# A change to a kernel

A Trainium2 kernel in raw Bass. Each change is traced through the code before it is run; then its result is given, and at the end why.

## The inputs

The reference program's inputs, by name, type and shape:

~~~text
x: float32 [4, 512, 256]
ctx_1024: float32 [4, 512, 256]
g_xattn: float32 [2]
g_ffn: float32 [2]
L0_xattn_W_q: float32 [256, 256]
L0_xattn_W_k: float32 [256, 256]
L0_xattn_W_v: float32 [256, 256]
L0_xattn_W_o: float32 [256, 256]
L0_ffn_scores: float32 [1024, 8]
L0_ffn_expert_weights: float32 [1024, 2]
L0_ffn_expert_indices: int32 [1024, 2]
L0_ffn_w1: float32 [8, 256, 1024]
L0_ffn_w2: float32 [8, 1024, 256]
L0_ffn_bias: float32 [256]
L1_xattn_Wq: float32 [256, 256]
L1_xattn_bq: float32 [256]
L1_xattn_Wk: float32 [256, 256]
L1_xattn_bk: float32 [256]
L1_xattn_Wv: float32 [256, 256]
L1_xattn_bv: float32 [256]
L1_xattn_Wo: float32 [256, 256]
L1_xattn_bo: float32 [256]
L1_ffn_w_gate: float32 [768, 256]
L1_ffn_w_up: float32 [768, 256]
L1_ffn_w_down: float32 [256, 768]
~~~

## The kernel

This version passes the check below. Parts that the changes do not touch are left out, as marked.

~~~python
from contextlib import ExitStack
import numpy as np
import concourse.bass as bass
from concourse import mybir
F32 = mybir.dt.float32
F32R = mybir.dt.float32r
BF16 = mybir.dt.bfloat16
I32 = mybir.dt.int32
I16 = mybir.dt.int16
U16 = mybir.dt.uint16
U32 = mybir.dt.uint32
ALU = mybir.AluOpType
ACT = mybir.ActivationFunctionType
AX = mybir.AxisListType
P = 128
D = 256
KC = D // P
B, S = 4, 512
NT = B * S // P
TB = S // P
H, DK = 16, 16
G = 4
# ... lines 23 to 29 left out
QF = 768
QC = QF // P
# ... lines 32 to 41 left out
PIECES = QC * 2
BANKS = QC * B
SIGS = 2
# ... lines 45 to 48 left out
def build_program(nc, io, out):
    with ExitStack() as ctx:
        def sb(name, shape, dt=F32):
            return ctx.enter_context(nc.sbuf_tensor(name, shape, dt))
        def sem(name):
            return ctx.enter_context(nc.semaphore(name))
        PS = ctx.enter_context(nc.psum_tensor("PS", [P, 8, 512], F32))
        with nc.sbuf_tensor("BIG", [P, 32768], F32) as BIG, nc.sbuf_tensor("KSt", [P, 4 * G * S], BF16) as KSt, \
                nc.sbuf_tensor("Pt", [P, 4096], F32) as Pt, nc.sbuf_tensor("VS", [P, NG, TB, G, DK + 1], F32) as VS, \
                nc.sbuf_tensor("OT", [P, 2, S], F32) as OT, nc.sbuf_tensor("TT", [P, 2, D], F32) as TT, \
                nc.sbuf_tensor("WO", [P, KC, D], F32) as WO:
            pass
        WG = sb("WG", [P, 2, 2, KC, QF], F32R)
        sb("over_weights", [P, 32768 - 4 * KC * QF])
        XH = sb("XH", [P, KC, B * S], F32R)
        XL = sb("XL", [P, KC, B * S], F32R)
        late = sb("late", [P, QC * D + 1024 * SIGS])
        X = sb("X", [P, NT, D])
        identf = sb("identf", [P, P])
        identb = sb("identb", [P, P], BF16)
        upper = sb("upper", [P, P])
        ones = sb("ones", [P, P])
        gates = sb("gates", [P, 4])
        tg = sb("tg", [P, 4])
        bias_row = sb("bias_row", [P, D])
        stats = sb("stats", [P, NT, 6])
        mv = sb("mv", [P, NT, 2])
        ve = sb("ve", [P, NT])
        sd = sb("sd", [P, NT])
# ... lines 78 to 97 left out
        before = sb("before", [P, ROUTED, E])
# ... lines 99 to 113 left out
        ws = sb("ws", [P, 3, 3, QC * D // BLOCK])
# ... lines 115 to 118 left out
        W1 = BIG[:, 0:E * KC * FF]
        W2 = BIG[:, E * KC * FF:2 * E * KC * FF]
        QS = BIG[:, 28672:32768].bitcast(BF16).rearrange("p (g h t) -> p g h t", g=NG, h=G)
        KS = KSt[:, :].rearrange("p (g h t) -> p g h t", g=NG, h=G)
        OALL = BIG[:, 24576:28672].rearrange("p (i n) -> p i n", i=NT)
        at = 0
        CT = BIG[:, at:at + 4096].rearrange("p (c t) -> p c t", c=KC); at += 4096
        XNT = BIG[:, at:at + 1024].rearrange("p (c t) -> p c t", c=KC); at += 1024
        PT = BIG[:, at:at + 3072].bitcast(BF16).rearrange("p (j r t) -> p j r t", j=4, r=PARTS); at += 3072
        VBS = BIG[:, at:at + B * TB * H * (DK + 1)].rearrange("p (b t h d) -> p b t h d", b=B, t=TB, h=H); at += B * TB * H * (DK + 1)
        VB_ONES = VBS.rearrange("p b t h d -> p (b t h) d")[:, :, DK:DK + 1]
        RB = BIG[:, at:at + 1024].rearrange("p (j t) -> p j t", j=2); at += 1024
        AW = BIG[:, at:at + 1536].rearrange("p (c n) -> p c n", c=3 * KC); at += 1536
        assert at <= E * KC * FF
        assert E * KC * FF <= 24576 - 3 * QC * D
# ... lines 134 to 136 left out
        XF = BIG[:, 6144:6144 + NT * D].rearrange("p (i n) -> p i n", i=NT)
# ... lines 138 to 218 left out
        xst_ready = sem("xst_ready")
        w1_staged = sem("w1_staged")
        h_done = sem("h_done")
        gelu_done = sem("gelu_done")
        y_done = sem("y_done")
        ys_ready = sem("ys_ready")
        ys_out = [sem(f"ys_out{q}") for q in range(2)]
        gathered = [sem(f"gathered{i}") for i in range(ROUTED)]
        combined = sem("combined")
# ... lines 228 to 234 stand in the diff
        nx_turned = sem("nx_turned")
        nxt_ready = sem("nxt_ready")
# ... lines 237 to 244 stand in the diff
        scales = sem("scales")
        q_magic = sem("q_magic")
        w_scales = sem("w_scales")
        qw_step = sem("qw_step")
        up_int = sem("up_int")
        sig_round = sem("sig_round")
        gate_scaled = sem("gate_scaled")
        o_scaled = sem("o_scaled")
        sig_done = sem("sig_done")
# ... lines 254 to 258 left out
        def moe_buffers():
            return dict(
                xs=k32[:, 0:512].rearrange("p (q n) -> p q n", q=2),
                xst=k32[:, 512:1024].rearrange("p (q n) -> p q n", q=2),
                ys=k32[:, 1024:1536].rearrange("p (q n) -> p q n", q=2),
                w1=Pt[:, :].rearrange("p (q c n) -> p q c n", q=2, c=KC),
                ht=[OT[:, :, :].rearrange("p q t -> p (q t)").rearrange("p (c n) -> p c n", c=FC),
                    VS[:, :, :, :, :].rearrange("p g t h d -> p (g t h d)")[:, 0:FF].rearrange("p (c n) -> p c n", c=FC)],
                got=BIG[:, 24576:28672].rearrange("p (k i n) -> p k i n", k=TOPK, i=ROUTED),
            )
# ... lines 269 to 279 stand in the diff
            )
        def quant_weight(k):
            w = Q["raw"][:, k * QC * D:(k + 1) * QC * D]
            return w, w.rearrange("p (b n) -> p b n", n=BLOCK), QC * D // BLOCK
        M = moe_buffers()
        Q = quant_buffers()
        def bank(i, k=1):
            return PS[:, i:i + k, :].rearrange("p a b -> p (a b)")
        ST = [bank(0, 2), bank(2, 2)]
        PV = bank(6)
        RING = [bank(4), bank(5), bank(7)]
# ... lines 291 to 311 left out
        def qk_bank(c):
            return bank(2 + c)
# ... lines 314 to 327 left out
        def wait(eng, s, value):
            if not isinstance(value, int) or value > 0:
                eng.wait_ge(s, value)
# ... lines 331 to 335 left out
        def over_tiles(eng, body, last=3):
# ... lines 337 to 342 left out
        def piece(ap, i):
            p, c = divmod(2 * i, QC)
            b = ORDER[1][p]
            return ap[:, c:c + 2, b * S:(b + 1) * S]
        def gate_piece(i):
            return piece(Q["gate"], i - 1) if i else gcol[:, 0:1]
        def sig_piece(i):
            return halves(Q["sig"][:, i % SIGS, :]) if i else gcol[:, 1:2]
        def halves(ap):
            return ap.rearrange("p (a n) -> p a n", a=2)
        def whole_piece(i):
            return halves(Q["whole"][:, i % WHOLES, :]) if i else gcol_int[:, 0:1]
        def steps_piece(i):
            return halves(Q["steps"][:, i % STEPS, :]) if i else gcol_steps[:, 0:1]
        def up_piece(i):
            return halves(Q["up"][:, i, :])
        def ups_piece(i):
            return halves(Q["ups"][:, i % UPS, :])
        def pair_banks(j):
# ... lines 362 to 368 stand in the diff
                return range(i - 1, i) if i > 0 else ()
            return range(i - 2, i - 1) if PAIRS_SOON + 1 < i <= PIECES else ()
        GATE_PARTS = PIECES + 1
        def gate_part(t):
            if t < PIECES - 1:
                return piece(Q["gate"], t), pair_banks(t), 2 * t + 2
            half = t - PIECES + 1
# ... lines 376 to 381 stand in the diff
        def tokens(i):
            return Q["gate"][:, :, i * P:(i + 1) * P]
        ORDER = [[0, 1, 2, 3], [2, 3, 0, 1]]
        FFN_A, FFN_B = range(0, 10), range(10, NT)
        FFN_PARTS = {"ffn_a": FFN_A, "ffn_b": FFN_B}
        ACT_B = range(13, NT)
        def x_tiles(some):
            return [x_tile(1, i) for i in some]
        def x_tile(layer, i):
# ... lines 391 to 417 left out
        def _(sp):
# ... lines 419 to 517 left out
            def load_quantised():
                raw = Q["raw"]
                sp.dma_start(raw[:, 0:QC * D].rearrange("p (c n) -> p c n", c=QC),
                             io["w_gate"].rearrange("(c p) n -> p c n", p=P)).then_inc(qw_in, 16)
                sp.dma_start(raw[:, QC * D:2 * QC * D].rearrange("p (c n) -> p c n", c=QC),
                             io["w_up"].rearrange("(c p) n -> p c n", p=P)).then_inc(qw_in, 16)
                sp.dma_start(raw[:, 2 * QC * D:].rearrange("p (c n) -> p c n", c=KC),
# ... lines 525 to 614 left out
        def _(gp):
# ... lines 616 to 637 left out
            def low_part(layer, kind, p, c):
                gp.wait_ge(mid_done, made(layer, kind, p, c) + 1)
                gp.tensor_tensor(part_of(kind, p, c, 2), RB[:, c, :], part_of(kind, p, c, 1), ALU.subtract).then_inc(lo_done, 1)
# ... lines 641 to 677 left out
            def split_max(n, g):
# ... lines 679 to 681 left out
                wait(gp, max_turned, s)
                gp.tensor_tensor(MP[:, :, 0, :], MX[:, q, :, :], zero, ALU.subtract).then_inc(max_link, 1)
                gp.wait_ge(max_link, 3 * s + 1)
                gp.tensor_tensor(MD[:, :, :], MX[:, q, :, :], MP[:, :, 0, :], ALU.subtract).then_inc(max_link, 1)
                gp.wait_ge(max_link, 3 * s + 2)
                gp.tensor_tensor(MP[:, :, 1, :], MD[:, :, :], zero, ALU.subtract).then_inc(max_link, 1)
                gp.wait_ge(max_link, 3 * s + 3)
                gp.tensor_tensor(MP[:, :, 2, :], MD[:, :, :], MP[:, :, 1, :], ALU.subtract).then_inc(max_parts, 1)
# ... lines 690 to 764 left out
            def quantise(k):
# ... lines 766 to 768 left out
                factor = ws[:, k, 2, 0:nb].unsqueeze(2).to_broadcast([P, nb, BLOCK])
                scale = ws[:, k, 1, 0:nb].unsqueeze(2).to_broadcast([P, nb, BLOCK])
                gp.tensor_tensor(wb, wb, factor, ALU.mult).then_inc(qw_step, 1)
                for first, op0, second, op1 in ((MAGIC, ALU.add, 1.0, ALU.mult),
                                                (MAGIC + 7.0, ALU.min, MAGIC - 8.0, ALU.max),
                                                (-MAGIC, ALU.add, 1.0, ALU.mult)):
                    steps += 1
                    gp.wait_ge(qw_step, steps)
                    gp.tensor_scalar(w, w, first, second, op0, op1).then_inc(qw_step, 1)
# ... lines 778 to 789 stand in the diff
                    ap = Q["xt"][:, c, b * S:(b + 1) * S]
                    gp.wait_ge(nx_ready, KC * p + c + 1)
                    gp.tensor_scalar(ap, ap, -MAGIC, 1.0, ALU.add, ALU.mult).then_inc(x_whole, 1)
                    gp.wait_ge(x_whole, KC * (p - 1) + c + 1)
                    gp.tensor_tensor(XL[:, c, b * S:(b + 1) * S], ap, XH[:, c, b * S:(b + 1) * S].bitcast(F32),
# ... lines 795 to 807 stand in the diff
            load_weight(act, 0, 2, awv_in)
            load_context(act, 0, 1)
            load_weight(act, 0, 0, awq_in)
            load_context(act, 0, 2)
            load_context(act, 0, 3)
            act.wait_ge(gp_consts, 4)
            act.activation(table[:, :], zrow[:, 0:1], ACT.Sqrt)
            def norm(name):
                act.wait_ge(ln_var, NORM_NO[name] + 1)
                cols = norm_cols(name)
                act.activation(sd[:, cols], ve[:, cols], ACT.Sqrt).then_inc(ln_sd, 1)
            def high_part(layer, kind, p, c):
                act.wait_ge(qk_done, made(layer, kind, p, c) + 1)
                wait(act, part_out[slot(kind, p, c)], landed(layer, kind, p))
# ... lines 822 to 824 left out
                else:
                    act.activation(part_of(kind, p, c, 0), qk_bank(c), ACT.Copy).then_inc(hi_done, 1)
            def middle_part(layer, kind, p, c):
                act.wait_ge(r_done, made(layer, kind, p, c) + 1)
                act.activation(part_of(kind, p, c, 1), RB[:, c, :], ACT.Copy).then_inc(mid_done, 1)
# ... lines 830 to 834 left out
            def copy_xnt(layer, p, c):
# ... lines 836 to 838 left out
                act.activation(XNT[:, c, :], bank(c), ACT.Copy).then_inc(xnt_evac, 1)
# ... lines 840 to 844 left out
            def take_half(layer, p, half):
                act.wait_ge(v_done, 2 * (B * layer + p) + half + 1)
                act.activation(value_rows(p)[:, 2 * half:2 * half + 2, :, 0:DK].rearrange("p t h d -> p (t h) d"),
                               bank(6).rearrange("p (t d) -> p t d", d=DK), ACT.Copy).then_inc(v_taken, 1)
# ... lines 849 to 960 left out
            def copy_out(s, q):
                act.wait_ge(pv_done, 4 * (s + 1))
                wait(act, ot_turned, s - 1)
                act.activation(OT[:, q, :], PV, ACT.Copy).then_inc(ot_ready, 1)
            def copy_max(n, g, turned):
                act.wait_ge(max_turned, NG * n + g + 1)
                wait(act, max_rows[(g + 2) % NG], 16 * (n + g // 2))
                act.activation(MR[:, g % 2, :], turned[0:PARTS * G, 0:S // 2].bitcast(BF16),
                               ACT.Copy).then_inc(max_copied, 1)
# ... lines 970 to 972 left out
            def attention(layer):
                def batch(n, first, last):
                    for g in range(NG):
                        s = NG * n + g
                        for kc in range(TB):
                            u = 4 * s + kc
                            for half in range(2):
                                act.wait_ge(st_done, 2 * u + half + 1)
                                wait(act, pv_done, u - 1)
                                act.activation(PP[:, 2 * (kc % 2) + half, :, :].rearrange("p h t -> p (h t)"),
                                               ST[half], ACT.Exp, scale=DK ** -0.5).then_inc(exp_done, 1)
                            if kc == 0 and not (first and g == 0):
                                copy_out(s - 1, (g + 1) % 2)
                            if kc == 1 and not (last and g == NG - 1):
                                copy_max(n + (g + 1) // NG, (g + 1) % NG, LAST_MAX if last and g == 2 else TURNED_MAX)
                                load_max_rows(n + (g + 1) // NG, (g + 1) % NG)
                            if last and g >= 2:
# ... lines 990 to 998 stand in the diff
                wait(act, out_done, t - 1)
                act.activation(TT[:, i % 2, :], bank(source)[:, 0:D], ACT.Copy).then_inc(on_evac, 1)
            def write_norm(some):
                for i in some:
                    t = x_tile(1, i)
                    act.activation(XF[:, t, :], X[:, t, :], ACT.Identity, scale=rstd[:, i:i + 1],
                                   bias=shift[:, i:i + 1]).then_inc(xf_act, 1)
# ... lines 1006 to 1013 stand in the diff
                    if layer and i == W0_AT + 2:
                        act.activation(table[:, :], zrow[:, 0:1], ACT.Sqrt)
            prep_first()
            attention(0)
            tail(0)
            def expert_tile(m, q, t):
                if t is None or t + 1 < SLOT_TILES:
                    gelu(m, q, 1, t)
                act.wait_ge(y_done, 2 * m + q + 1)
                act.activation(M["ys"][:, q, :], bank(4 + q)[:, 0:D], ACT.Copy).then_inc(ys_ready, 1)
            def gelu(m, q, ahead, t):
                nq = (q + ahead) % 2
                for half in range(2):
                    act.wait_ge(h_done, 2 * (2 * m + q + ahead) + half + 1)
                    act.activation(M["ht"][nq][:, 4 * half:4 * half + 4, :].rearrange("p c n -> p (c n)"),
                                   bank(2 * nq + half), ACT.Gelu).then_inc(gelu_done, 1)
# ... lines 1030 to 1042 left out
            def copy_nx(p):
                b = ORDER[1][p]
                for c in range(KC):
                    act.wait_ge(nx_turned, KC * p + c + 1)
                    act.activation(Q["xt"][:, c, b * S:(b + 1) * S], bank(p % 2 * 2 + c), ACT.Copy).then_inc(nxt_ready, 1)
# ... lines 1048 to 1057 left out
            for p in range(B):
                b = ORDER[1][p]
                for c in range(KC):
                    ap = Q["xt"][:, c, b * S:(b + 1) * S]
                    act.activation(ap, ap, ACT.Identity, scale=sc[:, F_X:F_X + 1],
                                   bias=magic[:, 0:1]).then_inc(q_magic, 1)
            def copy_gates(some):
                for t in some:
                    to, source, made_by = gate_part(t)
                    act.wait_ge(ug_done, made_by)
# ... lines 1068 to 1079 stand in the diff
            def scale_up(i):
                act.wait_ge(scales, 4)
                wait(act, prod_done, PIECES + 1 + i - UPS + 1 if i >= UPS else 0)
                act.activation(ups_piece(i), up_piece(i) if i < PIECES - 1 else pair_banks(i), ACT.Copy,
                               scale=sc[:, F_U:F_U + 1]).then_inc(up_int, 1)
            act.wait_ge(scales, 2)
            for i in range(PIECES + 2):
                if i <= PIECES:
                    wait(act, prod_done, i - WHOLES + 1)
                    act.activation(whole_piece(i), gate_piece(i), ACT.Copy, scale=sc[:, F_G:F_G + 1]).then_inc(gate_int, 1)
                if i > 0:
                    act.wait_ge(gate_int, i)
                    wait(act, sig_round, i - SIGS)
                    act.activation(sig_piece(i - 1), whole_piece(i - 1), ACT.Sigmoid,
                                   scale=sc[:, S_G:S_G + 1]).then_inc(sig_done, 1)
                for j in pairs_at(i):
                    copy_pair(j)
            act.wait_ge(scales, 3)
            for i in range(PIECES):
                wait(act, prod_done, PIECES + 1 + i - WHOLES + 1 if i >= WHOLES else 0)
# ... lines 1100 to 1105 stand in the diff
                act.activation(token_part(i, 0), tokens(i), ACT.Copy, scale=sc[:, F_O:F_O + 1]).then_inc(o_high, 1)
                act.activation(tokens(i), tokens(i), ACT.Identity, scale=sc[:, F_O:F_O + 1],
                               bias=magic[:, 0:1]).then_inc(o_scaled, 1)
        @block.vector
        def _(dve):
            def route_slots():
                dve.wait_ge(idx_in, 16)
                link(dve, dve.tensor_copy(idxf[:, :, :], idx[:, :, :]))
                for e in range(E):
# ... lines 1115 to 1122 left out
            def route_places():
                dve.wait_ge(tile_sums, ROUTED + 4 + E)
                link(dve, dve.tensor_tensor(rt[2][:, :], upto[:, :], rt[1][:, :], ALU.subtract))
# ... lines 1126 to 1179 left out
            def moe_writes(name):
                for i in NORM_TILES[name]:
                    dve.tensor_scalar(XN_MOE[:, i, :], X[:, i, :], mv[:, i, 0:1], rstd[:, i:i + 1],
                                      ALU.subtract, ALU.mult).then_inc(xn_ready, 1)
# ... lines 1184 to 1195 left out
            def norm_write(to, tile, i):
                return dve.tensor_scalar(to[:, tile, :], X[:, tile, :], mv[:, i, 0:1], rstd[:, i:i + 1],
                                         ALU.subtract, ALU.mult)
            def rest_of(layer, kind, p, c):
                at = made(layer, kind, p, c)
                dve.wait_ge(hi_done, at + 1)
                wait(dve, lo_done, at - 1)
                if layer:
                    dve.scalar_tensor_tensor(RB[:, c, :], qk_bank(c), bias_of(kind, c),
                                             part_of(kind, p, c, 0), ALU.add, ALU.subtract).then_inc(r_done, 1)
                else:
                    dve.tensor_tensor(RB[:, c, :], qk_bank(c), part_of(kind, p, c, 0),
                                      ALU.subtract).then_inc(r_done, 1)
# ... lines 1209 to 1211 left out
            def low_part(layer, kind, p, c):
                dve.wait_ge(mid_done, made(layer, kind, p, c) + 1)
                dve.tensor_tensor(part_of(kind, p, c, 2), RB[:, c, :], part_of(kind, p, c, 1),
                                  ALU.subtract).then_inc(lo_done, 1)
# ... lines 1216 to 1226 left out
            def norm_writes(name, layer, p, tiles):
                for i in tiles:
                    dve.tensor_scalar(normed(layer, p + (i - tiles[0]) // TB)[:, (i - tiles[0]) % TB, :], X[:, i, :],
                                      mv[:, i, 0:1], rstd[:, i:i + 1], ALU.subtract, ALU.mult).then_inc(xn_ready, 1)
# ... lines 1231 to 1325 left out
            def maxima(n, g, some):
                wait(dve, max_parts, NG * n + g - 1)
# ... lines 1328 to 1331 left out
            def normalise(s, n, g, turned):
# ... lines 1333 to 1336 left out
                to = BIG[:, bass.ds(24576 + n * (TB * D), TB * D)].rearrange("p (t n) -> p t n", t=TB)
                dve.tensor_tensor(to[:, :, g * G * DK:(g + 1) * G * DK].rearrange("p t (h d) -> p t h d", h=G),
# ... lines 1339 to 1402 left out
            def update(layer, i, source):
# ... lines 1404 to 1407 left out
                dve.scalar_tensor_tensor(X[:, tile, :], bank(source)[:, 0:D], tg[:, layer:layer + 1], X[:, tile, :],
# ... lines 1409 to 1415 left out
            def stage_w1(m, q, ahead):
                t = 2 * m + q + ahead
                p = (q + ahead) % 2
                wait(dve, h_done, 2 * t - 2)
# ... lines 1420 to 1430 left out
            def slots_turned(m, q, ahead):
                dve.wait_ge(xs_turned, 2 * m + q + ahead + 1)
                dve.tensor_copy(M["xst"][:, (q + ahead) % 2, :],
                                bank(6 + (q + ahead) % 2)[:, 0:D]).then_inc(xst_ready, 1)
# ... lines 1435 to 1457 left out
                link(dve, dve.scalar_tensor_tensor(X[:, i, :], y0, ewt[:, i, 0:1], X[:, i, :], ALU.mult, ALU.add))
                dve.scalar_tensor_tensor(X[:, i, :], y1, ewt[:, i, 1:2], X[:, i, :],
                                         ALU.mult, ALU.add).then_inc(combined, 1)
            prep_second()
            attention(1)
            def col_abs_max(column, first, count):
                return dve.tensor_reduce(cmx[:, column:column + 1],
                                         XF[:, first:first + count, :].rearrange("p i n -> p (i n)"), AX.X, ALU.max,
                                         apply_absolute_value=True)
# ... lines 1467 to 1472 stand in the diff
            late_stats(range(6, 8))
            update_late(8)
            update_late(9)
            dve.wait_ge(x_upd, NT + 10)
            link(dve, late_stats(range(8, 10)))
            root_begin("ffn_a")
            update_late(10)
# ... lines 1480 to 1492 stand in the diff
            norm_var("ffn_b")
            dve.wait_ge(xf_act, 6)
            col_abs_max(0, 8, 6)
            link(dve, norm_rstd("ffn_b"))
            norm_shift("ffn_b")
            for i in range(FFN_B[0], ACT_B[0]):
                norm_write(XF, x_tile(1, i), i).then_inc(xf_dve, 1)
            dve.wait_ge(xf_act, len(FFN_A))
            col_abs_max(1, 14, 2)
# ... lines 1502 to 1506 left out
            spread_max(0, 7)
            link(dve, dve.tensor_scalar(sc[:, S_X:S_X + 1], sc[:, A_MAX:A_MAX + 1], 1.0 / QMAX, TINY, ALU.mult, ALU.max))
            dve.reciprocal(sc[:, F_X:F_X + 1], sc[:, S_X:S_X + 1]).then_inc(scales, 1)
            for p in range(B):
                b = ORDER[1][p]
                for c in range(KC):
                    dve.wait_ge(q_magic, KC * p + c + 1)
                    ap, high = Q["xt"][:, c, b * S:(b + 1) * S], XH[:, c, b * S:(b + 1) * S]
                    dve.tensor_scalar(high, ap, MAGIC, None, ALU.subtract).then_inc(nx_ready, 1)
                    if p == 0:
                        dve.wait_ge(nx_ready, c + 1)
                        dve.scalar_tensor_tensor(XL[:, c, b * S:(b + 1) * S], ap, MAGIC, high.bitcast(F32),
                                                 ALU.subtract, ALU.subtract).then_inc(x_low, 1)
# ... lines 1520 to 1522 left out
            def next_scale(col, unit, s_, f_):
                link(dve, dve.tensor_tensor(sc[:, T0:T0 + 1], sc[:, A_MAX + col:A_MAX + col + 1], unit, ALU.mult))
                link(dve, dve.tensor_scalar(sc[:, s_:s_ + 1], sc[:, T0:T0 + 1], 1.0 / QMAX, TINY, ALU.mult, ALU.max))
                link(dve, dve.reciprocal(sc[:, T1:T1 + 1], sc[:, s_:s_ + 1]))
                return dve.tensor_tensor(sc[:, f_:f_ + 1], sc[:, T1:T1 + 1], unit, ALU.mult)
            def gate_top(t):
                return dve.tensor_reduce(cmx[:, GATE_PARTS + t:GATE_PARTS + t + 1], gate_part(t)[0], AX.XY, ALU.max)
            for t in range(GATE_PARTS):
                dve.wait_ge(ug_copied, t + 1)
# ... lines 1532 to 1537 stand in the diff
            dve.tensor_reduce(gcol[:, 0:1], cmx[:, GATE_PARTS:2 * GATE_PARTS], AX.X, ALU.max)
            spread_max(1, 7)
            next_scale(0, sc[:, S_X:S_X + 1], S_G, F_G).then_inc(scales, 1)
            def pair_max(j):
                if j < PIECES - 1:
                    dve.wait_ge(up_copied, j + 1)
                    src = up_piece(j)
                else:
                    dve.wait_ge(ug_done, 2 * BANKS)
                    src = pair_banks(j)
# ... lines 1548 to 1557 left out
            for i in range(PIECES + 1):
                dve.wait_ge(sig_done, i + 1)
                dve.tensor_scalar(steps_piece(i), sig_piece(i), SIG_STEPS, None, ALU.mult).then_inc(sig_round, 1)
                for j in pairs_at(i):
                    pair_max(j)
                product(i)
            dve.wait_ge(prod_done, PIECES + 1)
            dve.tensor_reduce(cm[:, 0:1], cmx[:, 32:33 + PIECES], AX.X, ALU.max).then_inc(col_max, 1)
            link(dve, pair_max(PIECES - 1))
# ... lines 1567 to 1573 stand in the diff
                    ap = piece(Q["gate"], i)
                    dve.wait_ge(gate_scaled, i + 1)
                    dve.wait_ge(up_int, i + 1)
                    dve.tensor_tensor(ap, whole_piece(i + WHOLES), ups_piece(i), ALU.mult).then_inc(prod_done, 1)
                if i > 0:
                    dve.wait_ge(prod_done, PIECES + 1 + i)
                    last = dve.tensor_reduce(cmx[:, i - 1:i], piece(Q["gate"], i - 1), AX.XY, ALU.max,
                                             apply_absolute_value=True)
            link(dve, last)
            dve.tensor_reduce(cm[:, 0:1], cmx[:, 0:PIECES], AX.X, ALU.max).then_inc(col_max, 1)
            link(dve, dve.tensor_tensor(sc[:, UNIT:UNIT + 1], sc[:, S_2:S_2 + 1], sc[:, S_U:S_U + 1], ALU.mult))
            spread_max(4, 7)
# ... lines 1586 to 1591 stand in the diff
                    dve.scalar_tensor_tensor(token_part(i, 1), tokens(i), MAGIC, token_part(i, 0).bitcast(F32),
                                             ALU.subtract, ALU.subtract).then_inc(o_low, 1)
                if i >= 4:
                    j = i - 4
                    dve.wait_ge(dn_done, j + 1)
                    dve.scalar_tensor_tensor(X[:, j, :], bank(j % 4)[:, 0:D], sc[:, OUT_F:OUT_F + 1], X[:, j, :],
                                             ALU.mult, ALU.add).then_inc(y_final, 1)
        @block.tensor
        def _(pe):
            def keep_busy(count, to):
                for _ in range(count):
                    pe.matmul(to, ones[:, :], ones[:, :], start=True, stop=True)
# ... lines 1604 to 1794 left out
            def turn_x(layer, p, c):
# ... lines 1796 to 1801 left out
                wait(pe, xnt_evac, KC * (n - 1) + c + 1 if n else 0)
                for t in range(TB):
                    last = pe.transpose(bank(c)[:, t * P:(t + 1) * P], normed(layer, p)[:, t, c * P:(c + 1) * P],
                                        identf[:, :])
                last.then_inc(tr_done, 1)
            def key_step(layer, p, c, kc):
                if kc == 0:
                    wait(pe, r_done, made(layer, "k", p, c) - 1)
# ... lines 1810 to 1832 left out
            def value_steps(layer, p, some):
                n = B * layer + p
                for t in some:
                    if t % 2 == 0:
                        wait(pe, v_taken, 2 * n + t // 2)
                    if layer and p == 0:
                        pe.wait_ge(xst_ready, SLOT_TILES)
                    for kc in range(KC):
                        last = pe.matmul(bank(6)[:, (t % 2) * D:(t % 2) * D + D],
# ... lines 1842 to 1845 left out
            def max_scores(n, g, some, max_before=None, out_before=None):
                for i in some:
# ... lines 1848 to 1854 left out
                    else:
                        wait(pe, max_taken, 16 * (NG * n + g) + ring_before(i))
                    pe.matmul(ring(i), QS[0:ROWS, g, h, qc * P:(qc + 1) * P], KS[0:ROWS, g, h, :],
                              start=True, stop=True).then_inc(max_done, 1)
            def turn_max(n, g, ahead, to):
# ... lines 1860 to 1863 left out
                for t in range(TB):
                    last = pe.transpose(to[0:PARTS * G, t * P // 2:(t + 1) * P // 2].bitcast(BF16),
                                        MP[:, t, :, :].rearrange("p r h -> p (r h)"), identb[:, :])
                last.then_inc(max_turned, 1)
            def key_scores(s, n, g, kc, half):
                if kc == 0 and half == 0:
                    pe.wait_ge(max_rows[g], 16 * (n + 1))
                wait(pe, exp_done, 2 * (4 * s + kc) + half - 1)
# ... lines 1872 to 1876 left out
            def values(s, n, g, kc):
                pe.wait_ge(exp_done, 2 * (4 * s + kc) + 2)
                if kc == 0:
                    pe.wait_ge(v_stack[g], 16 * (n + 1))
                    wait(pe, ot_ready, s)
# ... lines 1882 to 1886 left out
            def turn_outputs(s, q, ahead, to):
# ... lines 1888 to 1893 left out
                for t in range(TB):
                    last = pe.transpose(to[:, t * P:(t + 1) * P], OT[:, q, t * P:(t + 1) * P], identf[:, :])
                last.then_inc(ot_turned, 1)
            def attention(layer):
# ... lines 1898 to 1923 left out
                                               s + 1, None if first and g == 0 else s - 1)
                                if kc == 1 and i == 1 and not (last and g == NG - 1):
                                    turn_max(n + (g + 1) // NG, (g + 1) % NG, None if early else s + 2,
                                             LAST_MAX if early else TURNED_MAX)
                            if kc == 2 and not (first and g == 0):
                                turn_outputs(s - 1, (g + 1) % 2, None if early else s + 2,
                                             LAST_OUT if early else TURNED_OUT)
                over_batches(pe, layer, batch)
                n = n0 + B - 1
# ... lines 1933 to 1952 stand in the diff
                t = NT * layer + i
                if i == 0:
                    pe.wait_ge(o_ready, NG * (B * layer + EARLY // TB))
                    pe.wait_ge(max_taken, 16 * NG * B * (layer + 1))
                elif to == 4:
                    pe.wait_ge(on_evac, t)
                elif i >= EARLY + 2:
                    pe.wait_ge(on_evac, t - 1)
                for c in range(KC):
                    last = pe.transpose(bank(to)[:, c * P:(c + 1) * P], OALL[:, i, c * P:(c + 1) * P], identf[:, :])
                last.then_inc(tro_done, 1)
            def project_out(layer, i, to):
# ... lines 1965 to 1973 left out
                for c in range(KC):
                    last = pe.matmul(bank(to)[:, 0:D], TT[:, i % 2, c * P:(c + 1) * P], WO[:, c, :],
                                     start=(c == 0), stop=(c == KC - 1))
                last.then_inc(out_done, 1)
            def tail(layer):
                pe.wait_ge(o_ready, NG * (B * layer + B - 1))
                pe.wait_ge(exp_done, 8 * NG * B * (layer + 1))
                for i in range(EARLY, NT + 1):
                    if i == EARLY + TB:
                        pe.wait_ge(o_ready, NG * B * (layer + 1))
                    if i < NT:
# ... lines 1985 to 1992 stand in the diff
            keep_busy(11, bank(7)[:, 0:P])
            prep_first()
            attention(0)
            tail(0)
            def turn_slots(m, q, ahead):
                p = (q + ahead) % 2
                pe.wait_ge(xs_in[p], 16 * (m + (q + ahead) // 2 + 1))
                wait(pe, xst_ready, 2 * m + q + ahead - 1)
                for c in range(KC):
                    last = pe.transpose(bank(6 + p)[:, c * P:(c + 1) * P], M["xs"][:, p, c * P:(c + 1) * P], identf[:, :])
                last.then_inc(xs_turned, 1)
            def hidden(m, q, ahead):
# ... lines 2005 to 2008 left out
                for half in range(2):
                    wait(pe, gelu_done, 2 * t + half - 3)
                    for f in range(FC // 2):
                        for c in range(KC):
                            last = pe.matmul(bank(2 * p + half)[:, f * P:(f + 1) * P],
# ... lines 2014 to 2016 left out
            def expert_tile(m, q, t):
# ... lines 2018 to 2024 left out
                wait(pe, ys_ready, n - 1)
                for c in range(FC):
                    last = pe.matmul(bank(4 + q)[:, 0:D], M["ht"][q][:, c, :],
# ... lines 2028 to 2030 left out
            keep_busy(14, bank(0)[:, 0:P])
# ... lines 2032 to 2047 left out
            def turn_nx(p, act_ones, dve_ones):
                pe.wait_ge(xf_act, act_ones)
                wait(pe, xf_dve, dve_ones)
                for c in range(KC):
                    wait(pe, nxt_ready, KC * (p - 2) + c + 1 if p > 1 else 0)
                    for t in range(TB):
                        last = pe.transpose(bank(p % 2 * 2 + c)[:, t * P:(t + 1) * P],
                                            XF[:, TB * ORDER[1][p] + t, c * P:(c + 1) * P], identf[:, :])
                    last.then_inc(nx_turned, 1)
            pe.wait_ge(on_evac, 2 * NT)
            turn_nx(0, TB, 0)
            pe.wait_ge(x_upd, 2 * NT - 2)
            turn_nx(1, 2 * TB, 0)
            turn_nx(2, len(FFN_A), 2)
            turn_nx(3, len(FFN_A) + len(ACT_B), len(FFN_B) - len(ACT_B))
            def spread_max(r, column, to):
                pe.wait_ge(col_max, r + 1)
                pe.matmul(bank(to)[:, 0:P], cm[:, column:column + 1].to_broadcast([P, P]), identf[:, :],
# ... lines 2066 to 2072 stand in the diff
                b = ORDER[1][p]
                if k >= 4 and k % 2 == 0:
                    if k < BANKS + 2:
                        pe.wait_ge(ug_copied, k // 2 - 1)
                    elif k == BANKS + 2:
                        pe.wait_ge(ug_copied, GATE_PARTS)
# ... lines 2079 to 2085 stand in the diff
                    for r in range(2):
                        pe.matmul(bank(k % 4), WG[:, r, w, kc, c * P:(c + 1) * P], XH[:, kc, b * S:(b + 1) * S],
                                  start=(kc == 0 and r == 0), stop=False)
                for kc in range(KC):
                    if k < BANKS and c == 0:
                        if p == 0:
                            pe.wait_ge(x_low, kc + 1)
                        else:
                            pe.wait_ge(x_low_late, KC * (p - 1) + kc + 1)
                    last = pe.matmul(bank(k % 4), WG[:, 0, w, kc, c * P:(c + 1) * P], XL[:, kc, b * S:(b + 1) * S],
                                     start=False, stop=(kc == KC - 1))
# ... lines 2097 to 2120 stand in the diff
                                     start=False, stop=(c == QC - 1))
                last.then_inc(dn_done, 1)
_NAMES = ("x", "ctx_t", "gates", "attn_w", "attn_bqk", "attn_bvo", "expert_indices", "expert_weights", "moe_bias", "w1", "w2",
          "w_gate", "w_up", "w_down")
def layout(inputs):
    a = {k: np.ascontiguousarray(v) for k, v in inputs.items()}
    def by_step(w):
        return np.ascontiguousarray(w.reshape(w.shape[:-1] + (NG, G, DK)).swapaxes(-1, -2)).reshape(w.shape)
    def by_partition(w):
# ... lines 2130 to 2163 left out
~~~

## The check

Each version is built for the chip and then run in the instruction-level simulator with its race detector on. The run must end, and the outputs must be finite and agree with the reference within bounds. A version can fail by a data race, a semaphore race, a deadlock, NaN or inf, wrong values, a read of memory that it has not written, or a refusal by the build. The simulator fills memory that was never written with NaN and refuses most reads of bytes that still belong to an earlier tile.

## Change 1, to the kernel above

~~~diff
--- before.py
+++ after.py
@@ -228,7 +228,8 @@
         qw_in = sem("qw_in")
         qw_ready = sem("qw_ready")
         qwt_turned = sem("qwt_turned")
-        qwt_ready = sem("qwt_ready")
+        w_high = sem("w_high")
+        w_low = sem("w_low")
         col_max = sem("col_max")
         max_spread = sem("max_spread")
         nx_ready = sem("nx_ready")
@@ -237,8 +238,6 @@
         ug_done = sem("ug_done")
         ug_copied = sem("ug_copied")
         up_copied = sem("up_copied")
-        qw_split = sem("qw_split")
-        split_step = sem("split_step")
         x_low = sem("x_low")
         x_low_late = sem("x_low_late")
         x_whole = sem("x_whole")
@@ -269,11 +268,10 @@
         def quant_buffers():
             return dict(
                 raw=BIG[:, 24576 - 3 * QC * D:24576],
-                wt=[BIG[:, 28672:28672 + QC * D], BIG[:, 30208:30208 + QC * D], late[:, 0:QC * D]],
                 up=BIG[:, 18432:18432 + 1024 * (PIECES - 1)].rearrange("p (q n) -> p q n", q=PIECES - 1),
                 gate=BIG[:, 6144:18432].rearrange("p (c t) -> p c t", c=QC),
                 xt=BIG[:, 24576:28672].rearrange("p (c t) -> p c t", c=KC),
-                sig=late[:, QC * D:QC * D + 1024 * SIGS].rearrange("p (q n) -> p q n", q=SIGS),
+                sig=late[:, 0:1024 * SIGS].rearrange("p (q n) -> p q n", q=SIGS),
                 whole=BIG[:, 29696:29696 + 512 * WHOLES].bitcast(I16).rearrange("p (q n) -> p q n", q=WHOLES),
                 steps=BIG[:, 31744:31744 + 512 * STEPS].bitcast(U16).rearrange("p (q n) -> p q n", q=STEPS),
                 ups=KSt[:, :].bitcast(I16).rearrange("p (q n) -> p q n", q=UPS),
@@ -362,7 +360,8 @@
             return PS[:, 2 * (j % 2):2 * (j % 2) + 2, :]
         assert QC % 2 == 0 and PIECES == BANKS // 2
         W0_AT = 2 * TB + 2
-        W2_AT = BANKS * 3 // 4
+        W0_TURNS = [W0_AT, W0_AT + 1, W0_AT + 3]
+        W2_AT = BANKS + 8
         PAIRS_SOON = 3
         def pairs_at(i):
             if i <= PAIRS_SOON:
@@ -376,6 +375,11 @@
             return piece(Q["gate"], PIECES - 1)[:, half:half + 1, :], pair_banks(PIECES - 1)[:, half:half + 1, :], BANKS - 1 + half
         OUT_RING = 4
         WD = [XL[:, :, :].rearrange("p c t -> p (c t)")[:, r * QC * D:(r + 1) * QC * D] for r in range(2)]
+        def weight_part(k, a, r):
+            whole = WD[r] if k == 2 else WG[:, r, k, :, :].rearrange("p c n -> p (c n)")
+            return whole[:, a * 512:a * 512 + 512]
+        def weight_bank(k, a):
+            return bank(4 + a if k else 6 + a % 2)
         def token_part(i, r):
             at = (i % OUT_RING * 2 + r) * QC * P
             return WG[:, :, :, :, :].rearrange("p r k c n -> p (r k c n)")[:, at:at + QC * P].rearrange("p (c t) -> p c t", c=QC)
@@ -778,12 +782,6 @@
                 steps += 1
                 gp.wait_ge(qw_step, steps)
                 gp.tensor_tensor(wb, wb, scale, ALU.mult).then_inc(qw_ready, 1)
-            def split_weight(k):
-                high, low = WD if k == 2 else [WG[:, r, k, :, :].rearrange("p c n -> p (c n)") for r in range(2)]
-                gp.wait_ge(qwt_ready, 3 * k + 3)
-                gp.tensor_scalar(high, Q["wt"][k], 1.0, 1.0, ALU.mult, ALU.mult).then_inc(split_step, 1)
-                gp.wait_ge(split_step, k + 1)
-                gp.tensor_tensor(low, Q["wt"][k], high.bitcast(F32), ALU.subtract).then_inc(qw_split, 1)
             def split_x(p):
                 b = ORDER[1][p]
                 for c in range(KC):
@@ -795,13 +793,9 @@
                                      ALU.subtract).then_inc(x_low_late, 1)
             quantise(0)
             quantise(1)
-            split_weight(0)
             for p in range(1, B):
                 split_x(p)
             quantise(2)
-            split_weight(1)
-            gp.wait_ge(ug_done, 2 * BANKS)
-            split_weight(2)
         @block.scalar
         def _(act):
             load_first_context(act, 0)
@@ -990,9 +984,9 @@
                                 copy_turned(layer, TB * (g - 2) + kc, 4)
                 over_batches(act, layer, batch)
                 copy_out(NG * B * (layer + 1) - 1, 1)
-            def copy_weight(k, a, source):
+            def high_weight(k, a):
                 act.wait_ge(qwt_turned, 3 * k + a + 1)
-                act.activation(Q["wt"][k][:, a * 512:a * 512 + 512], bank(source), ACT.Copy).then_inc(qwt_ready, 1)
+                act.activation(weight_part(k, a, 0), weight_bank(k, a), ACT.Copy).then_inc(w_high, 1)
             def copy_turned(layer, i, source):
                 t = NT * layer + i
                 act.wait_ge(tro_done, t + 1)
@@ -1006,8 +1000,8 @@
             def tail(layer):
                 for i in range(EARLY, NT):
                     copy_turned(layer, i, i % 2)
-                    if layer and W0_AT <= i < W0_AT + 3:
-                        copy_weight(0, i - W0_AT, 6 + (i - W0_AT) % 2)
+                    if layer and i in W0_TURNS:
+                        high_weight(0, W0_TURNS.index(i))
                     if layer and i >= NT - 3:
                         act.wait_ge(ln_rstd, 1)
                         write_norm(FFN_A[2 * (i - NT + 3):2 * (i - NT + 3) + 2])
@@ -1068,12 +1062,9 @@
                     act.activation(to, source, ACT.Copy).then_inc(ug_copied, 1)
             copy_gates(range(2))
             for a in range(3):
-                copy_weight(1, a, 4 + a)
+                high_weight(1, a)
             act.activation(table[:, :], magic[:, 0:1], ACT.Sigmoid)
-            copy_gates(range(2, W2_AT // 2))
-            for a in range(3):
-                copy_weight(2, a, 4 + a)
-            copy_gates(range(W2_AT // 2, GATE_PARTS))
+            copy_gates(range(2, GATE_PARTS))
             def copy_pair(j):
                 act.wait_ge(ug_done, BANKS + 2 * j + 2)
                 act.activation(up_piece(j), pair_banks(j), ACT.Copy).then_inc(up_copied, 1)
@@ -1100,6 +1091,8 @@
                 act.activation(whole_piece(i + WHOLES), piece(Q["gate"], i), ACT.Copy,
                                scale=sc[:, F_2:F_2 + 1]).then_inc(gate_scaled, 1)
                 scale_up(i)
+            for a in range(3):
+                high_weight(2, a)
             act.wait_ge(scales, 5)
             for i in range(NT):
                 wait(act, dn_done, i - OUT_RING + 1)
@@ -1467,6 +1460,10 @@
             def spread_max(r, source):
                 dve.wait_ge(max_spread, r + 1)
                 link(dve, dve.tensor_reduce(sc[:, A_MAX:A_MAX + 1], bank(source)[:, 0:P], AX.X, ALU.max))
+            def low_weight(k, a):
+                dve.wait_ge(w_high, 3 * k + a + 1)
+                dve.tensor_tensor(weight_part(k, a, 1), weight_bank(k, a), weight_part(k, a, 0).bitcast(F32),
+                                  ALU.subtract).then_inc(w_low, 1)
             def update_late(i):
                 update(1, i, 2 + i % 4)
             dve.wait_ge(x_upd, NT + 8)
@@ -1480,13 +1477,16 @@
             root_end("ffn_a")
             norm_shift("ffn_a")
             update_late(11)
+            low_weight(0, 0)
             dve.wait_ge(x_upd, NT + 12)
             late_stats(range(10, 12))
             update_late(12)
+            low_weight(0, 1)
             update_late(13)
             dve.wait_ge(x_upd, NT + 14)
             late_stats(range(12, 14))
             update_late(14)
+            low_weight(0, 2)
             update_late(15)
             dve.wait_ge(x_upd, 2 * NT)
             link(dve, late_stats(range(14, NT)))
@@ -1532,6 +1532,8 @@
                 last = gate_max(t)
                 if t < GATE_PARTS - 1:
                     gate_top(t)
+                if 2 <= t < 5:
+                    low_weight(1, t - 2)
             link(dve, last)
             dve.tensor_reduce(cm[:, 0:1], cmx[:, 0:GATE_PARTS], AX.X, ALU.max).then_inc(col_max, 1)
             link(dve, gate_top(GATE_PARTS - 1))
@@ -1567,7 +1569,7 @@
             dve.tensor_reduce(cm[:, 1:2], cmx[:, 0:PIECES], AX.X, ALU.max).then_inc(col_max, 1)
             spread_max(2, 7)
             next_scale(0, sc[:, S_G:S_G + 1], S_2, F_2).then_inc(scales, 1)
-            spread_max(3, 6)
+            spread_max(3, 0)
             next_scale(0, sc[:, S_X:S_X + 1], S_U, F_U).then_inc(scales, 1)
             for i in range(PIECES + 1):
                 if i < PIECES:
@@ -1586,6 +1588,8 @@
             next_scale(0, sc[:, UNIT:UNIT + 1], S_O, F_O).then_inc(scales, 1)
             link(dve, dve.scalar_tensor_tensor(sc[:, OUT_F:OUT_F + 1], sc[:, S_O:S_O + 1], -1.0, tg[:, 3:4],
                                                ALU.mult, ALU.mult))
+            for a in range(3):
+                low_weight(2, a)
             for i in range(NT + 4):
                 if i < NT:
                     dve.wait_ge(o_scaled, i + 1)
@@ -1933,20 +1937,20 @@
                 s = NG * n + NG - 1
                 values(s, n, NG - 1, TB - 1)
                 project_out(layer, EARLY - 1, 5)
-            def turn_weight(k, a, to):
+            def turn_weight(k, a):
                 if a == 0:
                     pe.wait_ge(qw_ready, k + 1)
                 if k == 0:
                     pe.wait_ge(o_ready, 2 * NG * B)
-                    wait(pe, qwt_ready, a - 1)
+                    wait(pe, w_low, a - 1)
                 else:
                     pe.wait_ge(x_upd, 2 * NT)
-                    pe.wait_ge(qwt_ready, 3 * k)
+                    pe.wait_ge(w_low, 3 * k)
                 chunks = QC if k < 2 else KC
                 w = Q["raw"][:, k * QC * D:(k + 1) * QC * D].rearrange("p (c n) -> p c n", c=chunks)
                 for n in range(4 * a, 4 * a + 4):
                     ci, co = n // chunks, n % chunks
-                    last = pe.transpose(bank(to)[:, n % 4 * P:(n % 4 + 1) * P],
+                    last = pe.transpose(weight_bank(k, a)[:, n % 4 * P:(n % 4 + 1) * P],
                                         w[:, co, ci * P:(ci + 1) * P], identf[:, :])
                 last.then_inc(qwt_turned, 1)
             def turn_tile(layer, i, to):
@@ -1985,8 +1989,8 @@
                         turn_tile(layer, i, i % 2)
                     if i > EARLY:
                         project_out(layer, i - 1, 2 + (i - 1) % 4)
-                    if layer and W0_AT <= i < W0_AT + 3:
-                        turn_weight(0, i - W0_AT, 6 + (i - W0_AT) % 2)
+                    if layer and i in W0_TURNS:
+                        turn_weight(0, W0_TURNS.index(i))
                     if i == EARLY:
                         turn_outputs(NG * B * (layer + 1) - 1, 1, None, LAST_OUT)
             pe.wait_ge(gp_consts, 3)
@@ -2066,7 +2070,7 @@
                           start=True, stop=True).then_inc(max_spread, 1)
             spread_max(0, 0, 7)
             for a in range(3):
-                turn_weight(1, a, 4 + a)
+                turn_weight(1, a)
             pe.wait_ge(nxt_ready, KC * B)
             for k in range(2 * BANKS):
                 c, p, w = k % QC, k // QC % B, k // BANKS
@@ -2079,7 +2083,8 @@
                     else:
                         pe.wait_ge(up_copied, (k - BANKS) // 2 - 1)
                 if k % BANKS == 0:
-                    pe.wait_ge(qw_split, w + 1)
+                    pe.wait_ge(w_high, 3 * w + 3)
+                    pe.wait_ge(w_low, 3 * w + 3)
                 for kc in range(KC):
                     if k < BANKS and c == 0:
                         pe.wait_ge(nx_ready, KC * p + kc + 1)
@@ -2097,24 +2102,28 @@
                 last.then_inc(ug_done, 1)
                 if k == W2_AT - 1:
                     for a in range(3):
-                        turn_weight(2, a, 4 + a)
+                        turn_weight(2, a)
                 if k == BANKS:
                     spread_max(1, 0, 7)
             spread_max(2, 0, 7)
-            spread_max(3, 1, 6)
+            spread_max(3, 1, 0)
             pe.wait_ge(prod_done, 2 * PIECES - 2)
-            keep_busy(20, bank(5)[:, 0:P])
+            keep_busy(28, bank(1)[:, 0:P])
             spread_max(4, 0, 7)
-            keep_busy(4, bank(5)[:, 0:P])
-            pe.wait_ge(qw_split, 3)
+            keep_busy(8, bank(1)[:, 0:P])
+            pe.wait_ge(w_high, 9)
             for i in range(NT):
                 pe.wait_ge(o_high, i + 1)
                 if i >= 4:
                     pe.wait_ge(y_final, i - 3)
                 for c in range(QC):
-                    for r in range(2):
-                        pe.matmul(bank(i % 4)[:, 0:D], token_part(i, 0)[:, c, :], WD[r][:, c * D:(c + 1) * D],
-                                  start=(c == 0 and r == 0), stop=False)
+                    pe.matmul(bank(i % 4)[:, 0:D], token_part(i, 0)[:, c, :], WD[0][:, c * D:(c + 1) * D],
+                              start=(c == 0), stop=False)
+                if i == 0:
+                    pe.wait_ge(w_low, 9)
+                for c in range(QC):
+                    pe.matmul(bank(i % 4)[:, 0:D], token_part(i, 0)[:, c, :], WD[1][:, c * D:(c + 1) * D],
+                              start=False, stop=False)
                 pe.wait_ge(o_low, i + 1)
                 for c in range(QC):
                     last = pe.matmul(bank(i % 4)[:, 0:D], token_part(i, 1)[:, c, :], WD[0][:, c * D:(c + 1) * D],
~~~

### Trace

1. Hunks in order.
- Semaphores: `qwt_ready`, `qw_split`, `split_step` go; `w_high`, `w_low` come.
- `quant_buffers`: `wt` goes; `sig` moves to `late[:, 0:2048]`.
- `W0_TURNS` = [10, 11, 13] (TB=4); `W2_AT` goes from 18 to 32 (BANKS = 6*4 = 24).
- New `weight_part` (512 columns of WG or WD) and `weight_bank` (6,7,6 for k=0; 4,5,6 for k=1 and 2).
- GpSimd: `split_weight` and its `ug_done` wait go.
- ACT: `high_weight`; k=0 in the tail, k=1 after two gate copies, k=2 after the scale loop.
- DVE: `low_weight`; k=0 after updates 11, 12, 14; k=1 at t=2..4; k=2 after OUT_F. `spread_max(3)` reads bank 0.
- PE: `turn_weight` waits on `w_low`; k=2 turns after k=31; spread 3 goes to bank 0; `keep_busy` to bank 1; the down product is reordered.

2. Layout. WG takes the first 6144 words of the released BIG: (r0,k0) 0:1536, (r0,k1) 1536:3072, (r1,k0) 3072:4608, (r1,k1) 4608:6144. XH (4096 words) lies on KSt (8192 bf16), XL on Pt, `late` on VS, OT, TT, WO. For k=0, block n goes to n*128 = ci*768 + co*128, which is WG `[c][n]`. For k=2, chunks=2 gives ci*256 + co*128, which is WD `[:, c*D:...]`. Three pieces of 512 cover 1536 exactly.

3. Operands. ACT reads PSUM and writes F32R in SBUF; the write of `token_part(i, 0)` is F32R too. DVE's subtract has one PSUM input and one SBUF input, inside the rule of at most one PSUM tensor that the Trainium skill's PSUM page gives. GpSimd touches no PSUM.

4. Do the new, earlier WG writes land on live data? `high_weight(0,0)` writes BIG 0:512 (under CT) at tile 10. It waits `qwt_turned` 1, which PE raises after `pe.wait_ge(o_ready, 2 * NG * B)` and after all its layer-1 attention matmuls, and those complete in order. The low piece reaches 3072:3584 and later 4608, under CT and XNT, behind `w_high`. k=1 lies under PT's first 1024 words, whose last users are attention's; the turn comes after `x_upd` 2*NT. XF and the gates start at 6144. The CT readers themselves are in unprinted lines, but the printed CT/XNT path ends in PE.

5. Tail banks. Tile transposes use 0 and 1, projections 2..5, weights 6, 7, 6. The full `o_ready` frees bank 6 and whichever bank LAST_OUT names. a=2 reuses bank 6: `wait(pe, w_low, a - 1)` is 1, and the DVE increment follows both the ACT read (`w_high` 1) and its own read. ACT and DVE never read one bank together, as each DVE piece waits for its ACT piece and the reuse of bank 6 waits for `w_low`.

6. Can the tail lock? PE at i=13 does `turn_tile(13)`, `project_out(12)`, then waits `w_low` 1. DVE gets there after `update_late(11)`, whose projection PE issued at i=12, and after `w_high` 1, ACT's tile 10. ACT at 13 needs `copy_turned(13)` (already turned), then `qwt_turned` 3, then `ln_rstd`, which DVE made before update 11. `low_weight(0,1)` needs ACT tile 11. `low_weight(0,2)` follows update 14, whose projection comes at PE i=15 after ACT has left tile 13. No cycle.

7. k=1. PE waits `w_low` 3 and `x_upd` 2*NT, so banks 4, 5, 6 are read out. Bank 7's spread 0 needs `col_max` 1, made by DVE after `low_weight(0,1)`. PE at k=0 waits 3 and 3. ACT copies gates 0 and 1, then makes the three highs. DVE at t=2 waits `ug_copied` 3, which comes after those highs; t=2..4 brings `w_low` to 6. PE at k=24 waits 6 and 6; up to there it needs only `ug_copied` values that ACT supplies. The `last` linked after the loop is that of t=12, so the added instructions do not displace it.

8. k=2 raw lies at 23040:24576. Up pieces lie at 18432+1024j, so piece 4 (22528:23552) and piece 5 (23552:24576) cover it. Does `copy_pair(4)` overtake the transposes? It waits `ug_done` 24+8+2 = 34. PE increments to 32 at k=31, transposes, then runs k=32 and 33, so 34 is behind the transposes. `copy_pair(3)` (21504:22528) waits 32 and touches only raw[1], turned before the loop. `quantise(2)` follows `split_x`; `qw_ready` 3 is reachable. `w_low` 6 was already needed at k=24. This closes exactly.

9. Banks 4..6 now hold W2 from k=31 until late. Spread 1 and 2 use bank 7; spread 3 uses bank 0. Is bank 0 free? It held pair 10. `copy_pair(10)` increments `up_copied` 11, which `pair_max(10)` awaits before `col_max` 4, and spread 3 waits `col_max` 4. Pair 11 sits in banks 2 and 3, untouched by `scale_up(11)` sharing. `keep_busy` writes bank 1, also of pair 10. The down tile 0 rewrites bank 0 after `o_high` 1, behind `scales` 5, behind DVE's read of spread 3.

10. WD aliases XL, read by up matmuls until k=47. The removed `gp.wait_ge(ug_done, 2 * BANKS)` guarded this. ACT's `high_weight(2)` stands after `act.wait_ge(scales, 3)` and `scales` 4; those follow `pair_max(11)`, with `dve.wait_ge(ug_done, 2 * BANKS)`. The order is kept, and DVE's low part inherits it through `w_high`.

11. End-stage progress. ACT makes the k=2 highs without needing `scales` 5. DVE raises `scales` 5 before `low_weight(2)`, which needs `w_high` 7..9. PE waits `w_high` 9, `o_high` 1, high products, `w_low` 9, low products, `o_low`. No loop. Token parts fill WG after its last reader, by the same `ug_done` chain. The accumulation starts once, at c=0, and stops once.

12. `sig` at `late[0:2048]` covers VS (1088 words) and most of OT. Their readers are layer-1 PE instructions that finished before the gate projection ACT waited for. `whole` and `steps` no longer share bytes with a staging buffer. Each new semaphore is incremented by one engine's compute instructions alone, so its waits are unambiguous. Step 9's "sharing" means only that bank 0 and pair 11's banks are disjoint.

13. Weighing: no fault follows from the printed lines. The riskiest accesses are ACT's writes of WD over XL, closed by `dve.wait_ge(ug_done, 2 * BANKS)` through `scales`, and up piece 4 over raw, closed by `act.wait_ge(ug_done, BANKS + 2 * j + 2)`. The forecast is a pass, with residual doubt about unprinted users of BIG's first words.

Verdict before the run: it passes the check (chance of passing: 86 in 100).

### Result

The version passed the check. It also gave the right result on a Trainium2 chip.

## Why change 1 passed

A near version read memory that it had not written, or went out of bounds:

~~~text
RuntimeError: Attempt to read data for sbuf tensor X (id: 18) accessed memory that's potentially conflicting with
  - OT (line 58, 
~~~

From that version to this one:

~~~diff
--- before.py
+++ after.py
@@ -63,5 +63,5 @@
         XH = sb("XH", [P, KC, B * S], F32R)
         XL = sb("XL", [P, KC, B * S], F32R)
-        late = sb("late", [P, 1024 * SIGS])
+        late = sb("late", [P, QC * D + 1024 * SIGS])
         X = sb("X", [P, NT, D])
         identf = sb("identf", [P, P])
@@ -272,5 +272,5 @@
                 gate=BIG[:, 6144:18432].rearrange("p (c t) -> p c t", c=QC),
                 xt=BIG[:, 24576:28672].rearrange("p (c t) -> p c t", c=KC),
-                sig=late[:, :].rearrange("p (q n) -> p q n", q=SIGS),
+                sig=late[:, 0:1024 * SIGS].rearrange("p (q n) -> p q n", q=SIGS),
                 whole=BIG[:, 29696:29696 + 512 * WHOLES].bitcast(I16).rearrange("p (q n) -> p q n", q=WHOLES),
                 steps=BIG[:, 31744:31744 + 512 * STEPS].bitcast(U16).rearrange("p (q n) -> p q n", q=STEPS),
~~~

Removing `wt[2]` leaves `late[:, 0:1024 * SIGS]`, 2048 words, as the only printed view of `late`. Yet `late` also reserves space. XH and XL occupy 4096 words each, over KSt and Pt. From the start of `late` the released tensors run: VS 0:1088, OT 1088:2112, TT 2112:2624, WO 2624:3136. `late = sb("late", [P, QC * D + 1024 * SIGS])` spans 1536 + 2048 = 3584 words, so X starts 448 words beyond WO.

The near version shrank it to `[P, 1024 * SIGS]`. X then started at 2048, on OT's last 64 words and on TT and WO. The message names X against OT before its printed part breaks off. The rule comes from the code and the message: buffers used in different phases may share bytes, but X lives through attention, while OT is in use.

The new writes are ordered too. `high_weight(2, a)` overwrites XL only after `scales` 3, which follows `dve.wait_ge(ug_done, 2 * BANKS)`. Up piece 4 overwrites `raw[2]` only after `ug_done` 34, behind the transposes PE issued after k = 31. Each low part waits for its `w_high`, and each reuse of a weight bank for `w_low`, so ACT and DVE do not read one weight bank together.

The trace in hindsight. The forecast was right. Steps 8 and 10 closed the ordering risks, but no step added up `late` against VS, OT, TT and WO; step 12 placed only `sig` inside it, so what the near version broke went unexamined.

Step 4 is false in "k=1 lies under PT's first 1024 words": k=1 holds 1536:3072 and 4608:6144, and only 5120:6144 is under PT; the rest is under CT and XNT.

Step 7 is false in "up to there it needs only `ug_copied` values": PE also waits on `nx_ready`, `x_low` and `x_low_late`.

Step 12 is false in "`whole` and `steps` no longer share bytes with a staging buffer" as far as `steps` goes: the old `wt[1]` ended at 30208 + 1536 = 31744, where `steps` starts, so only `whole`, from 29696, had shared bytes with the staging buffers.

Step 4 left the CT readers to unprinted lines; the simulator and chip runs showed no fault there.

To carry over. When a change removes the last use of part of a tensor that also reserves space over released buffers, add up the old buffers' extents in words and check that the next long-lived tensor still starts beyond them, even if the remaining view needs less.
